# Moving the y1 stores and the layer-1 stripe loads from the sync queue to the scalar queue, leaving the weight-sum pipeline to the sync queue, and splitting the second-layer evictions

A Trainium2 kernel in raw Bass, reviewed for correctness before it was run.

## The reference

~~~python
import numpy as np
import jax
import jax.numpy as jnp
def _softmax(x, axis=-1):
    return jax.nn.softmax(x, axis=axis)
def _gelu(x):
    return jax.nn.gelu(x, approximate=True)
def _silu(x):
    return jax.nn.silu(x)
def _sigmoid(x):
    return jax.nn.sigmoid(x)
def _layernorm(x, axis=-1, eps=1e-05):
    m = jnp.mean(x, axis=axis, keepdims=True)
    v = jnp.var(x, axis=axis, keepdims=True)
    return (x - m) / jnp.sqrt(v + eps)
def _scatter_add(tgt, idx, src, axis=0):
    return tgt.at[idx].add(src)
def _segment_sum(src, seg, n):
    return jax.ops.segment_sum(src, seg, n)
kernel_name = 'mk_gnn_preln_d1_gnn_r8_fece94'
def setup_inputs(seed: int=0):
    np.random.seed(seed)
    _w = jnp.asarray
    def _rec_inputs():
        import jax
        import jax.numpy as jnp
        _gk = jax.random.key(seed)
        x = -6.415e-05 + 1 * jax.random.normal(jax.random.fold_in(_gk, 1), (1250, 1024), jnp.float32)
        _s = jax.random.randint(jax.random.fold_in(_gk, 2), (20000,), 0, 1250, jnp.int32)
        _d = jax.random.randint(jax.random.fold_in(_gk, 3), (20000,), 0, 1250, jnp.int32)
        _loop = jnp.arange(1250, dtype=jnp.int32)
        src = jnp.concatenate([_s, _d, _loop])
        dst = jnp.concatenate([_d, _s, _loop])
        _o = jnp.argsort(dst, stable=True)
        src = src[_o]
        dst = dst[_o]
        return (x, src, dst)
    x, src, dst = _rec_inputs()
    def _L0_gnn_setup():
        import jax, jax.numpy as jnp
        import numpy as np
        N_NODES = 1250
        N_EDGES = 10000
        D = 1024
        def _sage_sum(h, src, dst, Ws, Wn, b):
            h_neigh = jax.ops.segment_sum(h[src], dst, num_segments=N_NODES)
            return h @ Ws + h_neigh @ Wn + b
        key = jax.random.key(seed)
        ks = jax.random.split(key, 8)
        s = 1.0 / np.sqrt(D)
        x = jax.random.normal(ks[0], (N_NODES, D), dtype=jnp.float32)
        edge_index = jax.random.randint(ks[1], (2, N_EDGES), 0, N_NODES, dtype=jnp.int32)
        Ws1 = jax.random.normal(ks[2], (D, D), dtype=jnp.float32) * s
        Wn1 = jax.random.normal(ks[3], (D, D), dtype=jnp.float32) * s
        b1 = jnp.zeros((D,), dtype=jnp.float32)
        Ws2 = jax.random.normal(ks[4], (D, D), dtype=jnp.float32) * s
        Wn2 = jax.random.normal(ks[5], (D, D), dtype=jnp.float32) * s
        b2 = jnp.zeros((D,), dtype=jnp.float32)
        return {'x': x, 'edge_index': edge_index, 'Ws1': Ws1, 'Wn1': Wn1, 'b1': b1, 'Ws2': Ws2, 'Wn2': Wn2, 'b2': b2}
    _L0_gnn_all = _L0_gnn_setup()
    _L0_gnn_in = {k: v for k, v in _L0_gnn_all.items() if k in ('Ws1', 'Wn1', 'b1', 'Ws2', 'Wn2', 'b2')}
    del _L0_gnn_all
    return {'x': x, 'src': src, 'dst': dst, 'L0_gnn_Ws1': _L0_gnn_in['Ws1'], 'L0_gnn_Wn1': _L0_gnn_in['Wn1'], 'L0_gnn_b1': _L0_gnn_in['b1'], 'L0_gnn_Ws2': _L0_gnn_in['Ws2'], 'L0_gnn_Wn2': _L0_gnn_in['Wn2'], 'L0_gnn_b2': _L0_gnn_in['b2']}
def reference(x, src, dst, L0_gnn_Ws1, L0_gnn_Wn1, L0_gnn_b1, L0_gnn_Ws2, L0_gnn_Wn2, L0_gnn_b2):
    import jax
    import jax.numpy as jnp
    def _L0_gnn_ref(x, edge_index, Ws1, Wn1, b1, Ws2, Wn2, b2):
        import jax, jax.numpy as jnp
        import numpy as np
        N_NODES = 1250
        N_EDGES = 10000
        D = 1024
        def _sage_sum(h, src, dst, Ws, Wn, b):
            h_neigh = jax.ops.segment_sum(h[src], dst, num_segments=N_NODES)
            return h @ Ws + h_neigh @ Wn + b
        src, dst = (edge_index[0], edge_index[1])
        h = _sage_sum(x, src, dst, Ws1, Wn1, b1)
        h = _sage_sum(h, src, dst, Ws2, Wn2, b2)
        return h
    edge_index = jnp.stack([src, dst])
    h = jnp.maximum(_layernorm(x, axis=-1), 0.0)
    x = x + _L0_gnn_ref(h, edge_index, L0_gnn_Ws1, L0_gnn_Wn1, L0_gnn_b1, L0_gnn_Ws2, L0_gnn_Wn2, L0_gnn_b2)
    return x
_drawn_inputs = setup_inputs
def setup_inputs(seed=0):
    import zlib
    import numpy as np
    out = dict(_drawn_inputs(seed))
    spreads = {'L0_gnn_b1': (0.0, 0.8), 'L0_gnn_b2': (0.0, 0.8)}
    factors = {}
    for name, (base, spread) in spreads.items():
        noise = np.random.default_rng([zlib.crc32(name.encode()), seed]).standard_normal(out[name].shape)
        drawn = base * np.exp(spread * noise) if base else spread * noise
        out[name] = jnp.asarray(drawn.astype(out[name].dtype))
    for name, factor in factors.items():
        out[name] = (out[name] * factor).astype(out[name].dtype)
    return out
~~~

## The kernel before

This version passed the check below.

Parts that the change does not touch are left out, as marked.

~~~python
import concourse.bass as bass
from concourse import mybir
from contextlib import ExitStack
F32 = mybir.dt.float32
F32R = mybir.dt.float32r
F16 = mybir.dt.float16
I32 = mybir.dt.int32
ALU = mybir.AluOpType
ACT = mybir.ActivationFunctionType
P = 128
N = 1250
D = 1024
E = 41250
KF = D // P
NT = -(-N // P)
LAST = N - (NT - 1) * P
NPAD = NT * P
HALF = D // 2
HI, LO = 0, 1
PRODUCTS = ((HI, HI), (HI, LO), (LO, HI))
CH = ((0, 416), (416, 416), (832, 418))
WIN = 16
NW = NPAD // WIN
WPT = P // WIN
ROW = 5
ROWX = 16
EROWS = E // ROW
SAMPLE = 3
EP = 125
EPP = E // EP
RPP = EPP // ROW
NSAMP = RPP // SAMPLE
KEY = WIN + 2
ANY = 8
NCOL = NT * WIN
GROUP = 3
NG = -(-NW // GROUP)
HOT = 4
NS = NW // 2
SPW = WPT // 2
SLAB_LAG = 6
EPS = 1e-5
EARLY = 8
LEAD, SPAN = 0, 80
LO_LAG = 8
HOT_AHEAD = 3
KB = KF // 2
MB = NT // 2
ROWS2 = MB * P
LEFT = {1: ((0, 0), (1, 1), ALU.add), 2: ((1, 0), (1, 1), ALU.add), 3: ((0, 0),), 4: ((1, 1),),
        5: ((0, 0), (0, 1), ALU.add), 6: ((1, 0), (0, 0), ALU.subtract), 7: ((0, 1), (1, 1), ALU.subtract)}
RIGHT = {1: ((0, 0), (1, 1), ALU.add), 2: ((0, 0),), 3: ((0, 1), (1, 1), ALU.subtract), 4: ((1, 0), (0, 0), ALU.subtract),
         5: ((1, 1),), 6: ((0, 0), (0, 1), ALU.add), 7: ((1, 0), (1, 1), ALU.add)}
TARGETS = {1: ((0, 0, ALU.add), (1, 1, ALU.add)), 2: ((1, 0, ALU.add), (1, 1, ALU.subtract)),
           3: ((0, 1, ALU.add), (1, 1, ALU.add)), 4: ((0, 0, ALU.add), (1, 0, ALU.add)),
           5: ((0, 0, ALU.subtract), (0, 1, ALU.add)), 6: ((1, 1, ALU.add),), 7: ((0, 0, ALU.add),)}
SEQUENCE = (("s", 3), ("s", 6), ("y", 7), ("s", 7), ("y", 4), ("s", 4), ("y", 1), ("s", 1), ("y", 5), ("s", 5),
            ("y", 2), ("s", 2), ("y", 3), ("y", 6))
STEPS = len(SEQUENCE) * KB
PARTIALS = len(SEQUENCE) * MB
BANKS2 = (6, 7, 0, 1, 2, 3, 4, 5)
PREP = 5
QUARTERS = ((0, 0), (1, 1), (0, 1), (1, 0))
SUMS = (1, 3, 6, 4, 7)
BATCHES = tuple((what, k) for what in ("s", "y") for k in range(KB))
NSUMS = len(BATCHES) * len(SUMS)
PARTS = 2 * (KF - 1)
LOAD_AT = 2
def new_left(p):
    return p == 0 or SEQUENCE[p - 1][1] != SEQUENCE[p][1]
def left_number(p, k):
    return sum(new_left(q) for q in range(p)) * KB - (not new_left(p)) * KB + k
def left_is_sum(p):
    return len(LEFT[SEQUENCE[p][1]]) == 3
def right_is_sum(p):
    return len(RIGHT[SEQUENCE[p][1]]) == 3
def left_sums(p):
    return sum(KB for q in range(p + 1) if new_left(q) and left_is_sum(q))
def right_sums(n):
    return sum(right_is_sum(q // KB) for q in range(n))
def sum_of(n):
    what, m = SEQUENCE[n // KB]
    return BATCHES.index((what, n % KB)) * len(SUMS) + SUMS.index(m)
def prepared(part):
    return [i for i in range(NSUMS) if 1 + i * PARTS // NSUMS == part]
def evictions():
    seen = set()
    for p, (what, m) in enumerate(SEQUENCE):
        blocks = [(what, row, col) for row, col, _ in TARGETS[m]]
        for i in range(MB):
            for row, col, op in TARGETS[m]:
                yield p, i, row, col, op, "ACT" if what == "y" and (what, row, col) not in seen else "DVE"
        seen.update(blocks)
def evicted(engine, g):
    return sum(e[5] == engine and e[0] * MB + e[1] <= g for e in evictions())
def writes_of(what, row, col, i):
    seen, found = {"ACT": 0, "DVE": 0}, []
    for p, j, r, c, _, engine in evictions():
        seen[engine] += 1
        if (SEQUENCE[p][0], r, c, j) == (what, row, col, i):
            found.append((p, engine, seen[engine]))
    return found
def up(size):
    return -(-size // 32) * 32
def rows_of(t):
    return LAST if t == NT - 1 else P
def group_of(w):
# ... lines 108 to 110 left out
def slab_sequence():
    for i in (*range(EARLY, NT - 2), (NT - 2, NT - 1), (NT, NT + 1), *range(NT + 2, 2 * NT - 2)):
        tiles = i if isinstance(i, tuple) else (i,)
        yield from (("y1", tile, k) for k in range(KF) for tile in tiles)
    a, b = 2 * NT - 2, 2 * NT - 1
    yield from (("y1", i, k) for i in (a, b) for k in (5, 6))
    yield from (("y1", i, k) for i in (a, b) for k in (7, 0, 1, 2, 3, 4))
def first_slab(i):
    return 5 if i >= 2 * NT - 2 else 0
def last_slab(i):
    return 4 if i >= 2 * NT - 2 else KF - 1
def stage1_order():
    order, w = [], 0
    for n, slab in enumerate(slab_sequence()):
        order.append(slab)
        while w < NW and LEAD + (group_of(w) + 1) * GROUP * SPAN // NW <= n:
            order.append(("count", w))
            w += 1
    return order[:-12] + [("check",)] + order[-12:]
def y1_ends():
    events = stage1_order()
    return {max(p for p, e in enumerate(events) if e[:2] == ("y1", i)): i for i in range(EARLY, 2 * NT)}
def sync_order():
    ends = y1_ends()
    yield ("windows", EARLY - 1)
    for p, event in enumerate(stage1_order()):
        if event[:2] == ("y1", NT - 1):
            yield ("slab", event[2])
            if event[2] == 2:
                yield ("windows", EARLY)
        if event == ("y1", 2 * NT - 1, 6):
            yield ("w_st", 0)
        if p in ends:
            yield ("y1", ends[p])
            if ends[p] == NT - 1:
                yield ("windows", EARLY + 1)
def scalar_order():
    ends = y1_ends()
    slabs = [p for p, event in enumerate(stage1_order()) if event[:2] == ("y1", NT - 1)]
    for p, event in enumerate(stage1_order()):
        if p in ends:
            yield ("y1", ends[p])
        if event[0] == "count" and last_of_group(event[1]):
            yield ("count", group_of(event[1]))
        if p - SLAB_LAG in slabs:
            yield ("slab", slabs.index(p - SLAB_LAG))
def vector_order():
    yield from (("hot", u) for u in range(HOT_AHEAD))
    slabs = [p for p, event in enumerate(stage1_order()) if event[:2] == ("y1", NT - 1)]
    for p, event in enumerate(stage1_order()):
        if event[0] == "count" and event[1] % 2 == 0 and event[1] // 2 + HOT_AHEAD < NS:
            yield ("hot", event[1] // 2 + HOT_AHEAD)
        if p - LO_LAG in slabs:
            yield ("slab", slabs.index(p - LO_LAG))
def gnn_kernel(nc, x, src, dst, ws1, wn1, b1, ws2, wn2, b2, out):
    edge_rows = nc.dram_tensor("edge_rows", (EROWS + P + 3, ROWX), F16, kind="Internal").ap()
    y1_dram = nc.dram_tensor("y1_dram", (N, D), F32, kind="Internal").ap()
    sums_dram = nc.dram_tensor("sums_dram", (NSUMS, P, 2, HALF), F32, kind="Internal").ap()
    ctx = ExitStack()
    with ctx:
# ... lines 171 to 173 left out
        def sem(name):
            return ctx.enter_context(nc.semaphore(name))
# ... lines 176 to 178 left out
        HT = at("HT", [P, 2, KF, NPAD], F32R, 0)
        AT = at("AT", [P, NT, NPAD], F32R, AT0)
        xin = at("xin", [P, NT, D], F32, AT0)
        hbuf = at("hbuf", [P, 2, D], F32, AT0 + NT * D * 4)
        W = at("W", [P, KF, 2, HALF], F32R, W0)
# ... lines 184 to 187 left out
        HOT_END = o
# ... lines 189 to 248 left out
        PS = ctx.enter_context(nc.psum_tensor("PS", [P, 8, 512], F32))
        PSF = PS[:, :, :].rearrange("p b n -> p (b n)")
# ... lines 251 to 278 left out
        COUNT_BANKS = (4, 5)
        ACH = ((0, 4), (4, 4), (8, 2))
        CHBANK = ((0, 1, 2), (3, 4, 5))
        def h1_block(row, col, k):
            return h1T[:, col * KB + k, row * ROWS2:(row + 1) * ROWS2]
        def result(what, row, col, i):
            return (s2 if what == "s" else y2)[:, row * MB + i, col * HALF:(col + 1) * HALF]
        def wait_step(engine, n):
            p, k = divmod(n, KB)
            if k == KB - 1:
                engine.wait_ge(tile_done, (p + 1) * MB)
            else:
                engine.wait_ge(step_done, p * (KB - 1) + k + 1)
        block = ctx.enter_context(nc.Block())
        @block.sync
        def _(sp):
            def slab_used(k):
                if k == KF - 1:
                    sp.wait_ge(y1_done, NT)
                else:
                    sp.wait_ge(w_used, k + 1)
            def load_w(m, half, k):
                sp.dma_start(W_raw[:, k, LO, :],
                             m[k * P:(k + 1) * P, half * HALF:(half + 1) * HALF]).then_inc(w_raw[k], 16)
            def load_x_tile(t):
                r = rows_of(t)
                sp.dma_start(xin[:r, t, :], x[t * P:t * P + r, :]).then_inc(x_in_t[t], 16)
            sp.dma_start(xin[:, 0, 0:HALF], x[0:P, 0:HALF]).then_inc(x_in_first, 16)
# ... lines 307 to 321 left out
            sp.dma_start(edge_rows[0:EROWS, :].rearrange("(p r) c -> p (r c)", p=EP),
                         edge_f16[:, :, :].rearrange("p r c -> p (r c)")).then_inc(rows_saved, 16)
            def load_windows(a):
                _, rows = nc.values_load_multi_w_load_instructions(
                    row_i[0:1, a * WPT:(a + 1) * WPT], engines=(mybir.EngineType.SP,), min_val=0, max_val=EROWS,
                    skip_runtime_bounds_check_because="a count of sampled edges times 3, less 3 and at least 0: at most EROWS - 3")
                for j in range(WPT):
                    sp.dma_start(window_edges[:, a * WPT + j, :],
                                 edge_rows[bass.ds(rows[j], P), :]).then_inc(windows_in[a], 16)
            def save_y1(i):
                (half, t), r = divmod(i, NT), rows_of(i % NT)
                sp.wait_ge(y1_freed, Y1_BANKS + i + 1)
                sp.dma_start(y1_dram[t * P:t * P + r, half * HALF:(half + 1) * HALF],
                             y1_out[:r, i % 2, :]).then_inc(y1_saved[i % 2], 16)
            save_y1(0)
            sp.wait_ge(rows_saved, 32)
            sp.wait_ge(row_found, 1)
            for i in range(1, EARLY):
                load_windows(i - 1)
                save_y1(i)
            def load_w_st(j):
                sp.dma_start(W_st_raw[:, LO, :, :],
                             ws1[:, j * P:(j + 1) * P].rearrange("(k p) c -> p k c", p=P)).then_inc(wst_in, 16)
            for what, n in sync_order():
                if what == "slab":
                    slab_used(n)
                    load_w(wn1, 1, n)
                elif what == "w_st":
                    sp.wait_ge(w_used, KF - 1 + 2)
                    load_w_st(0)
                elif what == "windows":
                    load_windows(n)
                else:
                    save_y1(n)
            sp.wait_ge(flag_ready, 1)
            redo = sp.value_load(flag[0:1, 0:1], min_val=0, max_val=1)
            with sp.If(redo != 0):
                sp.wait_ge(counts_saved, NG)
                for t in range(NT):
                    sp.wait_ge(g_saved, t + 1)
                    sp.dma_start(AT[:, :, t * P:(t + 1) * P].bitcast(F32), any_cols[:, :, :]).then_inc(g_written, 16)
            def quarter(what, row, col, k, to):
                return sp.dma_start(to, (ws2 if what == "s" else wn2)[row * HALF + k * P:row * HALF + (k + 1) * P,
                                                                      col * HALF:(col + 1) * HALF])
            def load_quarters(batch):
                what, k = BATCHES[batch]
                sp.wait_ge(prep_summed, batch * len(SUMS))
                for q, (row, col) in enumerate(QUARTERS):
                    quarter(what, row, col, k, quarters[:, q, :]).then_inc(quarter_in[q], 16)
            def store_sums(part):
                for i in prepared(part):
                    sp.wait_ge(prep_lo, i + 1)
                    sp.dma_start(sums_dram[i, :, :, :], prep[:, i % PREP, :, :].bitcast(F32)).then_inc(prep_stored[i % PREP], 16)
                    batch, q = divmod(i, len(SUMS))
                    if q == LOAD_AT and batch + 1 < len(BATCHES):
                        load_quarters(batch + 1)
            for j in range(KF):
                if j:
                    sp.wait_ge(wst_used, j)
                    load_w_st(j)
                    store_sums(2 * j - 1)
                sp.wait_ge(y1_saved[0], NT * 16)
                sp.wait_ge(y1_saved[1], NT * 16)
                if j:
                    sp.wait_ge(h1_done, j)
                sp.dma_start(y_st_raw[:, LO, 0:NT - 1, :],
                             y1_dram[0:(NT - 1) * P, j * P:(j + 1) * P].rearrange("(s p) c -> p s c", p=P)).then_inc(yst_in, 16)
                sp.dma_start(y_st_raw[:LAST, LO, NT - 1, :],
                             y1_dram[(NT - 1) * P:N, j * P:(j + 1) * P]).then_inc(yst_in, 16)
                if j:
                    store_sums(2 * j)
                else:
                    load_quarters(0)
            def load_right(n):
                if n >= KB:
                    wait_step(sp, n - KB)
                elif n == KB - 1:
                    sp.wait_ge(h1_done, KF)
                if right_is_sum(n // KB):
                    sp.dma_start(right[:, KB - 1 - n % KB, :, :].bitcast(F32), sums_dram[sum_of(n), :, :, :]).then_inc(right_in[n % KB], 16)
                else:
                    what, m = SEQUENCE[n // KB]
                    quarter(what, *RIGHT[m][0], n % KB, right_sum[:, KB - 1 - n % KB, LO, :]).then_inc(right_in[n % KB], 16)
            def load_x(half, t):
                r = rows_of(t)
                sp.dma_start(s2[:r, t, half * HALF:(half + 1) * HALF],
                             x[t * P:t * P + r, half * HALF:(half + 1) * HALF]).then_inc(x2_in[half], 16)
            for i in range(PREP):
                sp.wait_ge(prep_stored[i], 16 * (NSUMS // PREP))
            for n in range(KB - 1):
                load_right(n)
            sp.wait_ge(wst_used, KF)
            for half in (1, 0):
                sp.dma_start(b2_sb[:, half, :], b2[half * HALF:(half + 1) * HALF].partition_broadcast(P)).then_inc(b2_in, 16)
# ... lines 416 to 422 left out
            for half in range(2):
                for t in range(NT):
                    r = rows_of(t)
                    sp.wait_ge(out_ready, half * NT + t + 1)
                    sp.dma_start(out[t * P:t * P + r, half * HALF:(half + 1) * HALF],
# ... lines 428 to 430 left out
        def _(pool):
# ... lines 432 to 437 left out
            nc.gpsimd.memset(unused[:, 0:1], 0.0).then_inc(hot_free, 2 * HOT)
            nc.gpsimd.memset(unused[:, 2:3], 0.0).then_inc(y1_freed, Y1_BANKS)
            nc.gpsimd.memset(unused[:, 3:4], 0.0).then_inc(h1_freed, 3 + 1)
            nc.gpsimd.memset(ident[:, :], 0.0).then_inc(pool_self, 1)
# ... lines 442 to 490 left out
            def prepare_sum(i):
# ... lines 492 to 494 left out
                if i >= PREP:
                    pool.wait_ge(prep_stored[i % PREP], 16 * (i // PREP))
                nc.gpsimd.tensor_tensor(prep_sum[:, i % PREP, LO, :], quarters[:, QUARTERS.index(a), :],
                                        quarters[:, QUARTERS.index(b), :], op).then_inc(prep_summed, 1)
            def prepare_low(i):
                pool.wait_ge(prep_hi, i + 1)
                nc.gpsimd.tensor_tensor(prep[:, i % PREP, LO, :], prep_sum[:, i % PREP, LO, :], prep[:, i % PREP, HI, :].bitcast(F32),
                                        ALU.subtract).then_inc(prep_lo, 1)
            for i in range(NSUMS):
# ... lines 504 to 506 left out
            for i in range(NSUMS - 2, NSUMS):
                prepare_low(i)
            pool.wait_ge(h1_done, 1)
            nc.gpsimd.memset(h1T[:, :, N:NPAD], 0.0).then_inc(h1_padded, 1)
            def add_bias(t):
                r = rows_of(t)
                pool.wait_ge(b2_in, 32)
                pool.wait_ge(x2_in[0], 16 * NT)
# ... lines 515 to 517 left out
            for n in range(STEPS):
                (p, k), m = divmod(n, KB), SEQUENCE[n // KB][1]
                if new_left(p) and left_is_sum(p):
                    wait_step(pool, n - KB)
                    a, b, op = LEFT[m]
                    pool.wait_ge(h1_freed, 1 + 3 + 3 * (KB if a[1] == b[1] == 0 else KF))
                    nc.gpsimd.tensor_tensor(left_sum[:, k, LO, :], h1_block(*a, k), h1_block(*b, k), op).then_inc(left_summed, 1)
                if 3 * KB <= n < 3 * KB + NT:
                    add_bias(n - 3 * KB)
        @block.scalar
        def _(act):
            def w_high(n, k):
                act.wait_ge(w_raw[k], 16 * (n // KF + 1))
                nc.scalar.activation(W[:, k, HI, :], W_raw[:, k, LO, :], ACT.Copy).then_inc(w_hi, 1)
            def save_y1(i):
                r = rows_of(i % NT)
                act.wait_ge(y1_done, i + 1)
                if i >= 2:
                    act.wait_ge(y1_saved[i % 2], 16 * (i // 2))
                nc.scalar.activation(y1_out[:r, i % 2, :], PS[:r, BR1 + i % Y1_BANKS, :], ACT.Copy).then_inc(y1_freed, 1)
            def transposed_high(t):
                r, b = rows_of(t), 2 * (t % 2)
                act.wait_ge(h_turned, t + 1)
                nc.scalar.activation(HT[:, HI, :, t * P:t * P + r],
                                     PSF[:, b * 512:b * 512 + D].rearrange("p (k c) -> p k c", k=KF)[:, :, 0:r],
                                     ACT.Copy).then_inc(ht_hi, 1)
            def normalize(t):
                r = rows_of(t)
                act.wait_ge(norm_ready, t + 1)
                if t >= 2:
                    act.wait_ge(h_turned, t - 1)
                nc.scalar.activation(hbuf[:r, t % 2, :], xin[:r, t, :], ACT.Relu, bias=norm[:r, t % 2, 0:1],
                                     scale=norm[:r, t % 2, 1:2]).then_inc(h_ready, 1)
            act.wait_ge(warm, 1)
            nc.scalar.activation(unused[:, 6:7], unused[:, 5:6], ACT.Relu)
            w_high(0, 0)
# ... lines 554 to 561 left out
            transposed_high(1)
            w_high(6, 6)
            w_high(7, 7)
            normalize(2)
            for t in range(2, NT):
                transposed_high(t)
                save_y1(t - 2)
                if t + 1 < NT:
                    normalize(t + 1)
            def w_st_high(j):
                act.wait_ge(wst_in, 16 * j + 16)
                nc.scalar.activation(W_st[:, HI, :, :], W_st_raw[:, LO, :, :], ACT.Copy).then_inc(wst_hi, 1)
            def save_counts(g):
                n = min(GROUP, NW - g * GROUP)
                act.wait_ge(hot_free, 2 * HOT + g * GROUP + n)
                nc.scalar.activation(
                    AT[:, :, g * GROUP * WIN:(g * GROUP + n) * WIN].rearrange("p c (w d) -> p c w d", w=n),
                    PS[:, COUNT_BANKS[g % 2], 0:n * NCOL].rearrange("p (w c d) -> p c w d", w=n, c=NT),
                    ACT.Copy, accum_out=degree[:, g:g + 1]).then_inc(counts_saved, 1)
            for what, n in scalar_order():
                if what == "slab":
                    w_high(KF + n, n)
                elif what == "count":
                    save_counts(n)
                else:
                    if n == 2 * NT - 1:
                        w_st_high(0)
                    save_y1(n)
            act.wait_ge(flag_ready, 1)
            redo = act.value_load(flag[0:1, 0:1], min_val=0, max_val=1)
            with act.If(redo != 0):
                for t in range(NT):
                    act.wait_ge(g_counts, t + 1)
                    if t:
                        act.wait_ge(g_written, 16 * t)
                    nc.scalar.activation(any_cols[:, :, :], PSF[:, 0:NT * P].rearrange("p (c d) -> p c d", c=NT),
                                         ACT.Copy).then_inc(g_saved, 1)
            def y_st_high(j):
                act.wait_ge(yst_in, 32 * j + 32)
                nc.scalar.activation(y_st[:, HI, 0:NT - 1, :], y_st_raw[:, LO, 0:NT - 1, :], ACT.Copy).then_inc(yst_hi, 1)
                nc.scalar.activation(y_st[:LAST, HI, NT - 1, :], y_st_raw[:LAST, LO, NT - 1, :], ACT.Copy).then_inc(yst_hi, 1)
            def h1_save(j, parity):
                act.wait_ge(h1_done, j + 1)
                for c, (o_, w_) in enumerate(CH):
                    nc.scalar.activation(h1T[:, bass.ds(j, 1), o_:o_ + w_], PS[:, CHBANK[parity][c], 0:w_].unsqueeze(1),
                                         ACT.Identity, bias=b1_sb[:, bass.ds(j, 1)]).then_inc(h1_freed, 1)
            act.wait_ge(consts_in, 16)
            y_st_high(0)
            def prepare_high(part):
                for i in prepared(part):
                    act.wait_ge(prep_summed, i + 1)
                    nc.scalar.activation(prep[:, i % PREP, HI, :], prep_sum[:, i % PREP, LO, :], ACT.Copy).then_inc(prep_hi, 1)
            for j in range(KF - 1):
                w_st_high(j + 1)
                prepare_high(2 * j + 1)
                y_st_high(j + 1)
                h1_save(j, j % 2)
                prepare_high(2 * j + 2)
            def evict(p):
                for q, i, row, col, _, engine in evictions():
                    if q == p and engine == "ACT":
                        g = p * MB + i
                        act.wait_ge(tile_done, g + 1)
                        if (row, col) == (1, 1):
                            act.wait_ge(x2_biased[0], NT)
                        nc.scalar.activation(result("y", row, col, i), PS[:, BANKS2[g % 8], :], ACT.Copy).then_inc(act_evicted, 1)
            def y2_split_high(half, t):
                r = rows_of(t)
                act.wait_ge(left_summed, left_sums(10 if half == 0 else len(SEQUENCE) - 1))
                act.wait_ge(dve_evicted, writes_of("y", t // MB, half, t % MB)[-1][2])
                nc.scalar.activation(y2_high[:r, 1 - half, t, :], y2[:r, t, half * HALF:(half + 1) * HALF],
                                     ACT.Copy).then_inc(y2_hi, 1)
            act.wait_ge(h1_padded, 1)
            for i in range(PREP):
                act.wait_ge(prep_stored[i], 16 * (NSUMS // PREP))
            for n in range(STEPS):
                (p, k), m = divmod(n, KB), SEQUENCE[n // KB][1]
                if n == KB:
                    h1_save(KF - 1, 1)
                if new_left(p):
                    if left_is_sum(p):
                        act.wait_ge(left_summed, left_sums(p) - KB + k + 1)
                        whole = left_sum[:, k, LO, :]
                    else:
                        if n >= KB:
                            wait_step(act, n - KB)
                        act.wait_ge(h1_freed, 1 + 3 + 3 * (KF if n >= KB else KB))
                        whole = h1_block(*LEFT[m][0], k)
                    nc.scalar.activation(left[:, k, HI, :], whole, ACT.Copy).then_inc(left_hi, 1)
                if not right_is_sum(p):
                    act.wait_ge(right_in[k], 16 * (p + 1))
                    nc.scalar.activation(right[:, KB - 1 - k, HI, :], right_sum[:, KB - 1 - k, LO, :], ACT.Copy).then_inc(right_hi, 1)
                if k == 2 and n >= KB:
                    evict(p - 1)
                if 11 * KB <= n < 11 * KB + NT:
                    y2_split_high(0, n - 11 * KB)
            evict(len(SEQUENCE) - 1)
            for t in range(NT):
                y2_split_high(1, t)
        @block.vector
        def _(dve):
            count = [0]
            def chain(ins):
                ins.then_inc(dve_self, 1)
                count[0] += 1
                dve.wait_ge(dve_self, count[0])
            def statistics(t):
                r = rows_of(t)
                if t == 0:
                    dve.wait_ge(x_in_first, 16)
# ... lines 672 to 681 left out
            def low_of_h(t):
                r, b = rows_of(t), 2 * (t % 2)
                dve.wait_ge(ht_hi, t + 1)
                nc.vector.tensor_tensor(
                    HT[:, LO, :, t * P:t * P + r],
                    PSF[:, b * 512:b * 512 + D].rearrange("p (k c) -> p k c", k=KF)[:, :, 0:r],
                    HT[:, HI, :, t * P:t * P + r].bitcast(F32), ALU.subtract).then_inc(ht_lo, 1)
            def cast_edges():
                dve.wait_ge(edges_in, 32)
                nc.vector.tensor_scalar(src_parts[:, 0, :], edge_ints[:, 0, :], P - 1, None, ALU.bitwise_and).then_inc(src_split, 1)
                nc.vector.tensor_scalar(src_parts[:, 1, :], edge_ints[:, 0, :], P.bit_length() - 1, None,
                                        ALU.logical_shift_right).then_inc(src_split, 1)
                def column(part):
                    return edge_f16[:, :, part * ROW:(part + 1) * ROW]
                nc.vector.tensor_copy(column(2), edge_ints[:, 1, :].rearrange("p (r c) -> p r c", c=ROW)).then_inc(edges_cast, 1)
# ... lines 697 to 752 left out
            with dve.If(redo != 0):
# ... lines 754 to 758 left out
                for t in range(NT):
# ... lines 760 to 768 left out
                    with dve.Fori(0, RPP // 2) as pair:
                        for q in range(2 * ROW):
                            odd, i = divmod(q, ROW)
                            dve.wait_ge(g_free, pair * (2 * ROW) + (t * EPP + q + 1))
                            nc.vector.tensor_scalar(any_m[:EP, q % 2, :], iota_m[:EP, :, 0],
# ... lines 774 to 776 left out
            for j in range(KF):
                dve.wait_ge(wst_hi, j + 1)
                nc.vector.tensor_tensor(W_st[:, LO, :, :], W_st_raw[:, LO, :, :], W_st[:, HI, :, :].bitcast(F32),
                                        ALU.subtract).then_inc(wst_lo, 1)
                dve.wait_ge(yst_hi, 2 * j + 2)
                nc.vector.tensor_tensor(y_st[:, LO, 0:NT - 1, :], y_st_raw[:, LO, 0:NT - 1, :],
                                        y_st[:, HI, 0:NT - 1, :].bitcast(F32), ALU.subtract).then_inc(yst_lo, 1)
                nc.vector.tensor_tensor(y_st[:LAST, LO, NT - 1, :], y_st_raw[:LAST, LO, NT - 1, :],
                                        y_st[:LAST, HI, NT - 1, :].bitcast(F32), ALU.subtract).then_inc(yst_lo, 1)
            def add_bias(t):
                r = rows_of(t)
                dve.wait_ge(b2_in, 32)
                dve.wait_ge(x2_in[1], 16 * NT)
                nc.vector.tensor_tensor(s2[:r, t, HALF:D], s2[:r, t, HALF:D], b2_sb[:r, 1, :], ALU.add).then_inc(x2_biased[1], 1)
            done = [0]
            def evict(p):
                what = SEQUENCE[p][0]
                for q, i, row, col, op, engine in evictions():
                    if q == p and engine == "DVE":
                        g, t = p * MB + i, row * MB + i
                        r = rows_of(t) if what == "s" else P
                        earlier = [w for w in writes_of(what, row, col, i) if w[0] < p]
                        if earlier:
                            dve.wait_ge(dve_evicted if earlier[-1][1] == "DVE" else act_evicted, earlier[-1][2])
                        else:
                            dve.wait_ge(x2_biased[col], t + 1)
                        dve.wait_ge(tile_done, g + 1)
                        dve.wait_ge(act_evicted, evicted("ACT", g))
# ... lines 805 to 807 left out
            def y2_split_low(half, t):
                r, c = rows_of(t), slice(half * HALF, (half + 1) * HALF)
                dve.wait_ge(y2_hi, half * NT + t + 1)
                nc.vector.tensor_tensor(y2_low[:r, t, c], y2[:r, t, c], y2_high[:r, 1 - half, t, :].bitcast(F32),
                                        ALU.subtract).then_inc(y2_lo, 1)
            for n in range(STEPS):
                (p, k), m = divmod(n, KB), SEQUENCE[n // KB][1]
                if n == KB:
                    for t in range(NT):
                        add_bias(t)
                if new_left(p):
                    dve.wait_ge(left_hi, left_number(p, k) + 1)
                    whole = left_sum[:, k, LO, :] if left_is_sum(p) else h1_block(*LEFT[m][0], k)
                    nc.vector.tensor_tensor(left[:, k, LO, :], whole, left[:, k, HI, :].bitcast(F32),
                                            ALU.subtract).then_inc(left_lo, 1)
                if not right_is_sum(p):
                    dve.wait_ge(right_hi, n - right_sums(n) + 1)
                    nc.vector.tensor_tensor(right[:, KB - 1 - k, LO, :], right_sum[:, KB - 1 - k, LO, :],
                                            right[:, KB - 1 - k, HI, :].bitcast(F32), ALU.subtract).then_inc(right_lo, 1)
                if k == 2 and n >= KB:
                    evict(p - 1)
                if 11 * KB <= n < 11 * KB + NT:
                    y2_split_low(0, n - 11 * KB)
            evict(len(SEQUENCE) - 1)
            for t in range(NT):
                y2_split_low(1, t)
            for half in range(2):
                for t in range(NT):
                    g, r = PARTIALS + half * NT + t, rows_of(t)
                    c = s2[:r, t, half * HALF:(half + 1) * HALF]
                    dve.wait_ge(dve_evicted, done[0])
                    dve.wait_ge(tile_done, g + 1)
                    nc.vector.tensor_tensor(c, c, PS[:r, BANKS2[g % 8], :], ALU.add).then_inc(out_ready, 1)
        @block.tensor
        def _(pe):
            def count_window(w):
                g, col, (u, e) = group_of(w), w % GROUP * NCOL, divmod(w, 2)
                pe.wait_ge(hot_ready, u + 1)
                if w % GROUP == 0 and g >= 2:
                    pe.wait_ge(counts_saved, g - 1)
                for i in range(ROW):
# ... lines 849 to 851 left out
            def slab_products(bank, t, k, first, last):
                r = rows_of(t)
                for m, (a, b) in enumerate(PRODUCTS):
                    ins = nc.tensor.matmul(PS[:r, bank, :], HT[:, a, k, t * P:t * P + r], W[:, k, b, :],
                                           start=first and m == 0, stop=last and m == 2)
                return ins
            def y1_products(i, k, first, last):
                (half, t), bank = divmod(i, NT), BR1 + i % Y1_BANKS
                if first:
                    pe.wait_ge(y1_freed, i + 1)
                    pe.wait_ge(ht_lo, t + 1)
                if t == 0:
# ... lines 864 to 925 left out
            def feature_tile(j, parity, dt):
# ... lines 927 to 929 left out
                for k in range(KF):
                    for m, (a, b) in enumerate(PRODUCTS):
                        for c, (o_, w_) in enumerate(CH):
                            ins = nc.tensor.matmul(PS[:, banks[c], 0:w_], W_st[:, a, k, :], HT[:, b, k, o_:o_ + w_],
                                                   start=k == 0 and m == 0, stop=False)
                ins.then_inc(wst_used, 1)
                pe.wait_ge(yst_lo, j * 2 + 2)
                for s in range(NT):
                    r = rows_of(s)
                    for part in (HI, LO):
                        for c, (o_, w_) in enumerate(CH):
                            ins = nc.tensor.matmul(PS[:, banks[c], 0:w_], y_st[:r, part, s, :].bitcast(dt),
                                                   AT[:r, s, o_:o_ + w_].bitcast(dt),
                                                   start=False, stop=s == NT - 1 and part == LO)
                ins.then_inc(h1_done, 1)
            def bank_free(g):
                if g < 8:
                    if g >= 2:
                        pe.wait_ge(h1_freed, 1 + 3 + 3 * (KF if BANKS2[g] > 2 else KF - 1))
                elif g - 8 < PARTIALS:
                    pe.wait_ge(act_evicted, evicted("ACT", g - 8))
                    pe.wait_ge(dve_evicted, evicted("DVE", g - 8))
                else:
                    pe.wait_ge(out_ready, g - 8 - PARTIALS + 1)
# ... lines 954 to 993 left out
def kernel(x, src, dst, L0_gnn_Ws1, L0_gnn_Wn1, L0_gnn_b1, L0_gnn_Ws2, L0_gnn_Wn2, L0_gnn_b2):
# ... lines 995 to 999 left out
    for name, a in (("x", x), ("src", src), ("dst", dst), ("ws1", L0_gnn_Ws1), ("wn1", L0_gnn_Wn1), ("b1", L0_gnn_b1),
# ... lines 1001 to 1003 left out
        args.append(nc.dram_tensor(name + "_in", a.shape, mybir.dt.from_np(a.dtype), kind="ExternalInput").ap())
    args.append(nc.dram_tensor("out_0", (N, D), F32, kind="ExternalOutput").ap())
# ... lines 1006 to 1009 left out
~~~

## The change

The change takes the per-tile work off the sync engine's queue. The scalar engine, which copies each y1 tile out of PSUM, now also issues its store to `y1_dram`, and it issues the `W_st_raw` and `y_st_raw` loads beside the copies that consume them. The sync engine is then free to run the quarter loads and `sums_dram` stores of the weight sums back to back, in 13 parts instead of 14. In the second layer, the first two tiles of each product are evicted before the operand splits of step `k == 2`, so that the tensor engine gets its banks back sooner.

~~~diff
--- before.py
+++ after.py
@@ -63,9 +63,9 @@
 QUARTERS = ((0, 0), (1, 1), (0, 1), (1, 0))
 SUMS = (1, 3, 6, 4, 7)
 BATCHES = tuple((what, k) for what in ("s", "y") for k in range(KB))
 NSUMS = len(BATCHES) * len(SUMS)
-PARTS = 2 * (KF - 1)
+PARTS = 2 * (KF - 1) - 1
 LOAD_AT = 2
 def new_left(p):
     return p == 0 or SEQUENCE[p - 1][1] != SEQUENCE[p][1]
 def left_number(p, k):
@@ -139,12 +139,10 @@
             if event[2] == 2:
                 yield ("windows", EARLY)
         if event == ("y1", 2 * NT - 1, 6):
             yield ("w_st", 0)
-        if p in ends:
-            yield ("y1", ends[p])
-            if ends[p] == NT - 1:
-                yield ("windows", EARLY + 1)
+        if p in ends and ends[p] == NT - 1:
+            yield ("windows", EARLY + 1)
 def scalar_order():
     ends = y1_ends()
     slabs = [p for p, event in enumerate(stage1_order()) if event[:2] == ("y1", NT - 1)]
     for p, event in enumerate(stage1_order()):
@@ -327,33 +325,23 @@
                     skip_runtime_bounds_check_because="a count of sampled edges times 3, less 3 and at least 0: at most EROWS - 3")
                 for j in range(WPT):
                     sp.dma_start(window_edges[:, a * WPT + j, :],
                                  edge_rows[bass.ds(rows[j], P), :]).then_inc(windows_in[a], 16)
-            def save_y1(i):
-                (half, t), r = divmod(i, NT), rows_of(i % NT)
-                sp.wait_ge(y1_freed, Y1_BANKS + i + 1)
-                sp.dma_start(y1_dram[t * P:t * P + r, half * HALF:(half + 1) * HALF],
-                             y1_out[:r, i % 2, :]).then_inc(y1_saved[i % 2], 16)
-            save_y1(0)
             sp.wait_ge(rows_saved, 32)
             sp.wait_ge(row_found, 1)
-            for i in range(1, EARLY):
-                load_windows(i - 1)
-                save_y1(i)
-            def load_w_st(j):
-                sp.dma_start(W_st_raw[:, LO, :, :],
-                             ws1[:, j * P:(j + 1) * P].rearrange("(k p) c -> p k c", p=P)).then_inc(wst_in, 16)
+            for a in range(EARLY - 1):
+                load_windows(a)
+            def load_w_st():
+                sp.dma_start(W_st_raw[:, LO, :, :], ws1[:, 0:P].rearrange("(k p) c -> p k c", p=P)).then_inc(wst_in, 16)
             for what, n in sync_order():
                 if what == "slab":
                     slab_used(n)
                     load_w(wn1, 1, n)
                 elif what == "w_st":
                     sp.wait_ge(w_used, KF - 1 + 2)
-                    load_w_st(0)
-                elif what == "windows":
+                    load_w_st()
+                else:
                     load_windows(n)
-                else:
-                    save_y1(n)
             sp.wait_ge(flag_ready, 1)
             redo = sp.value_load(flag[0:1, 0:1], min_val=0, max_val=1)
             with sp.If(redo != 0):
                 sp.wait_ge(counts_saved, NG)
@@ -374,25 +362,11 @@
                     sp.dma_start(sums_dram[i, :, :, :], prep[:, i % PREP, :, :].bitcast(F32)).then_inc(prep_stored[i % PREP], 16)
                     batch, q = divmod(i, len(SUMS))
                     if q == LOAD_AT and batch + 1 < len(BATCHES):
                         load_quarters(batch + 1)
-            for j in range(KF):
-                if j:
-                    sp.wait_ge(wst_used, j)
-                    load_w_st(j)
-                    store_sums(2 * j - 1)
-                sp.wait_ge(y1_saved[0], NT * 16)
-                sp.wait_ge(y1_saved[1], NT * 16)
-                if j:
-                    sp.wait_ge(h1_done, j)
-                sp.dma_start(y_st_raw[:, LO, 0:NT - 1, :],
-                             y1_dram[0:(NT - 1) * P, j * P:(j + 1) * P].rearrange("(s p) c -> p s c", p=P)).then_inc(yst_in, 16)
-                sp.dma_start(y_st_raw[:LAST, LO, NT - 1, :],
-                             y1_dram[(NT - 1) * P:N, j * P:(j + 1) * P]).then_inc(yst_in, 16)
-                if j:
-                    store_sums(2 * j)
-                else:
-                    load_quarters(0)
+            load_quarters(0)
+            for part in range(1, PARTS + 1):
+                store_sums(part)
             def load_right(n):
                 if n >= KB:
                     wait_step(sp, n - KB)
                 elif n == KB - 1:
@@ -529,13 +503,16 @@
             def w_high(n, k):
                 act.wait_ge(w_raw[k], 16 * (n // KF + 1))
                 nc.scalar.activation(W[:, k, HI, :], W_raw[:, k, LO, :], ACT.Copy).then_inc(w_hi, 1)
             def save_y1(i):
-                r = rows_of(i % NT)
+                (half, t), r = divmod(i, NT), rows_of(i % NT)
                 act.wait_ge(y1_done, i + 1)
                 if i >= 2:
                     act.wait_ge(y1_saved[i % 2], 16 * (i // 2))
                 nc.scalar.activation(y1_out[:r, i % 2, :], PS[:r, BR1 + i % Y1_BANKS, :], ACT.Copy).then_inc(y1_freed, 1)
+                act.wait_ge(y1_freed, Y1_BANKS + i + 1)
+                act.dma_start(y1_dram[t * P:t * P + r, half * HALF:(half + 1) * HALF],
+                              y1_out[:r, i % 2, :]).then_inc(y1_saved[i % 2], 16)
             def transposed_high(t):
                 r, b = rows_of(t), 2 * (t % 2)
                 act.wait_ge(h_turned, t + 1)
                 nc.scalar.activation(HT[:, HI, :, t * P:t * P + r],
@@ -567,8 +544,22 @@
                 transposed_high(t)
                 save_y1(t - 2)
                 if t + 1 < NT:
                     normalize(t + 1)
+            def load_w_st(j):
+                act.wait_ge(wst_used, j)
+                act.dma_start(W_st_raw[:, LO, :, :],
+                              ws1[:, j * P:(j + 1) * P].rearrange("(k p) c -> p k c", p=P)).then_inc(wst_in, 16)
+            def load_y_st(j):
+                if j:
+                    act.wait_ge(h1_done, j)
+                else:
+                    act.wait_ge(y1_saved[0], NT * 16)
+                    act.wait_ge(y1_saved[1], NT * 16)
+                act.dma_start(y_st_raw[:, LO, 0:NT - 1, :],
+                              y1_dram[0:(NT - 1) * P, j * P:(j + 1) * P].rearrange("(s p) c -> p s c", p=P)).then_inc(yst_in, 16)
+                act.dma_start(y_st_raw[:LAST, LO, NT - 1, :],
+                              y1_dram[(NT - 1) * P:N, j * P:(j + 1) * P]).then_inc(yst_in, 16)
             def w_st_high(j):
                 act.wait_ge(wst_in, 16 * j + 16)
                 nc.scalar.activation(W_st[:, HI, :, :], W_st_raw[:, LO, :, :], ACT.Copy).then_inc(wst_hi, 1)
             def save_counts(g):
@@ -604,23 +595,26 @@
                 act.wait_ge(h1_done, j + 1)
                 for c, (o_, w_) in enumerate(CH):
                     nc.scalar.activation(h1T[:, bass.ds(j, 1), o_:o_ + w_], PS[:, CHBANK[parity][c], 0:w_].unsqueeze(1),
                                          ACT.Identity, bias=b1_sb[:, bass.ds(j, 1)]).then_inc(h1_freed, 1)
+            load_y_st(0)
             act.wait_ge(consts_in, 16)
             y_st_high(0)
             def prepare_high(part):
                 for i in prepared(part):
                     act.wait_ge(prep_summed, i + 1)
                     nc.scalar.activation(prep[:, i % PREP, HI, :], prep_sum[:, i % PREP, LO, :], ACT.Copy).then_inc(prep_hi, 1)
             for j in range(KF - 1):
+                load_w_st(j + 1)
+                prepare_high(2 * j + 1)
                 w_st_high(j + 1)
-                prepare_high(2 * j + 1)
+                load_y_st(j + 1)
+                h1_save(j, j % 2)
                 y_st_high(j + 1)
-                h1_save(j, j % 2)
                 prepare_high(2 * j + 2)
-            def evict(p):
+            def evict(p, tiles):
                 for q, i, row, col, _, engine in evictions():
-                    if q == p and engine == "ACT":
+                    if q == p and i in tiles and engine == "ACT":
                         g = p * MB + i
                         act.wait_ge(tile_done, g + 1)
                         if (row, col) == (1, 1):
                             act.wait_ge(x2_biased[0], NT)
@@ -637,8 +631,10 @@
             for n in range(STEPS):
                 (p, k), m = divmod(n, KB), SEQUENCE[n // KB][1]
                 if n == KB:
                     h1_save(KF - 1, 1)
+                if k == 2 and n >= KB:
+                    evict(p - 1, range(2))
                 if new_left(p):
                     if left_is_sum(p):
                         act.wait_ge(left_summed, left_sums(p) - KB + k + 1)
                         whole = left_sum[:, k, LO, :]
@@ -651,12 +647,12 @@
                 if not right_is_sum(p):
                     act.wait_ge(right_in[k], 16 * (p + 1))
                     nc.scalar.activation(right[:, KB - 1 - k, HI, :], right_sum[:, KB - 1 - k, LO, :], ACT.Copy).then_inc(right_hi, 1)
                 if k == 2 and n >= KB:
-                    evict(p - 1)
+                    evict(p - 1, range(2, MB))
                 if 11 * KB <= n < 11 * KB + NT:
                     y2_split_high(0, n - 11 * KB)
-            evict(len(SEQUENCE) - 1)
+            evict(len(SEQUENCE) - 1, range(MB))
             for t in range(NT):
                 y2_split_high(1, t)
         @block.vector
         def _(dve):
@@ -788,12 +784,12 @@
                 dve.wait_ge(b2_in, 32)
                 dve.wait_ge(x2_in[1], 16 * NT)
                 nc.vector.tensor_tensor(s2[:r, t, HALF:D], s2[:r, t, HALF:D], b2_sb[:r, 1, :], ALU.add).then_inc(x2_biased[1], 1)
             done = [0]
-            def evict(p):
+            def evict(p, tiles):
                 what = SEQUENCE[p][0]
                 for q, i, row, col, op, engine in evictions():
-                    if q == p and engine == "DVE":
+                    if q == p and i in tiles and engine == "DVE":
                         g, t = p * MB + i, row * MB + i
                         r = rows_of(t) if what == "s" else P
                         earlier = [w for w in writes_of(what, row, col, i) if w[0] < p]
                         if earlier:
@@ -814,8 +810,10 @@
                 (p, k), m = divmod(n, KB), SEQUENCE[n // KB][1]
                 if n == KB:
                     for t in range(NT):
                         add_bias(t)
+                if k == 2 and n >= KB:
+                    evict(p - 1, range(2))
                 if new_left(p):
                     dve.wait_ge(left_hi, left_number(p, k) + 1)
                     whole = left_sum[:, k, LO, :] if left_is_sum(p) else h1_block(*LEFT[m][0], k)
                     nc.vector.tensor_tensor(left[:, k, LO, :], whole, left[:, k, HI, :].bitcast(F32),
@@ -824,12 +822,12 @@
                     dve.wait_ge(right_hi, n - right_sums(n) + 1)
                     nc.vector.tensor_tensor(right[:, KB - 1 - k, LO, :], right_sum[:, KB - 1 - k, LO, :],
                                             right[:, KB - 1 - k, HI, :].bitcast(F32), ALU.subtract).then_inc(right_lo, 1)
                 if k == 2 and n >= KB:
-                    evict(p - 1)
+                    evict(p - 1, range(2, MB))
                 if 11 * KB <= n < 11 * KB + NT:
                     y2_split_low(0, n - 11 * KB)
-            evict(len(SEQUENCE) - 1)
+            evict(len(SEQUENCE) - 1, range(MB))
             for t in range(NT):
                 y2_split_low(1, t)
             for half in range(2):
                 for t in range(NT):
~~~

## The check

The check is the build for the chip, then a run in the instruction-level simulator with its race detector on. The run must end, and the outputs must be finite and agree with the reference within bounds. The ways it can end:

A. it passes
B. a data race: two accesses to the same memory (SBUF, PSUM or DRAM) that nothing orders, a PSUM bank conflict among them
C. a semaphore race: a wait that different increments can meet, or an increment or clear that is not ordered with a wait and can change what the wait sees
D. deadlock or hang: instructions wait on each other for ever, whether the build finds the cycle, the simulator stops, or the run times out
E. NaN or inf turns up in an output or on the way
F. wrong values: finite, but they differ from the reference by more than the check allows
G. a read of memory that was never written or still holds another tile's data, or an access out of bounds
H. the build refuses the kernel: no space, an operand or instruction that the hardware rules do not allow, or a check of the builder such as low-precision accumulation
I. the chip stops the program with an error

## The review, before the run

**y1 stores.** ACT writes `y1_out[i % 2]` and waits `y1_freed >= Y1_BANKS + i + 1`, its own completion plus the Pool seed. Then it issues the store. Reuse waits `y1_saved[i % 2] >= 16 * (i // 2)`, which is exactly the number of earlier stores of that parity. `load_y_st(0)` waits `NT * 16` on both semaphores, and ten stores per parity give 160. Safe.

**W_st.** `load_w_st(j+1)` waits `wst_used >= j+1`. That covers the PE reads of both halves and, through `wst_lo`, the DVE reads. `w_st_high(j)` was awaited earlier, so `wst_in` has one load outstanding. Load 0 stays on SP behind `w_used >= 9`. Safe.

**y_st.** `load_y_st(j+1)` waits `h1_done >= j+1`, which follows `yst_lo` and `yst_hi`. The count of 32 per trip matches two DMAs. `y_st_high(j+1)` also follows that wait, so overwriting HI is safe.

**Deadlock in the feature loop.** Tile j needs `w_st_high(j)` and `y_st_high(j)`, both from trip j-1 or before the loop. Its banks need `h1_save(j-2)`. Of the feature tiles, ACT waits only on tile j in trip j, so there is no cycle between ACT and the tiles.

**Parts.** `1 + i * 13 // 40` gives 1 to 13: 0–3, then threes, ending with 37–39. ACT calls parts 1 to 14, and the last is empty. SP stores 1 to 13, so each `prep_stored` still reaches 128. Quarter batch b is loaded after store 5b-3, before sum 5b needs it. No cycle is visible.

**Evictions.** Tiles 0–1 then 2–4 keep each engine's order, so the numbers from `writes_of` and `evicted` hold. ACT's early eviction waits on `tile_done` of the previous product and on `x2_biased[0]`, neither of which needs step (p, 2). DVE waits on ACT but ACT's evictions do not wait on DVE. Safe.

**Windows.** They now run without the y1 pacing. `rows_saved` and `row_found` still precede them, and each goes to its own columns.

**Weight-sum buffers at the end of stage 1: least trusted.** Before, `load_quarters(0)` followed `sp.wait_ge(y1_saved[0], NT * 16)` and its partner. Those proved that PE had finished with `W`. Now it follows only the `flag_ready` branch, and its own wait is `prep_summed >= 0`, which is empty.

`stage1_order` puts `check` before the last twelve slabs, so `flag_ready` does not cover them. They read `W` slabs 7, 0, 1, 2, 3, 4. SP's latest wait on this traffic is `w_used >= 9`, which frees only slabs 5 and 6.

The layout lines are hidden, but sizes suggest aliasing. HT takes 81920 bytes per partition and AT 51200. During the feature tiles h1T (40960), `W_st` (8192), `y_st` (10240), `prep` (20480) and `quarters` (8192) must also fit. The sum is 221184 of the 229376 active bytes that the Trainium skill's SBUF page gives. So the 32768 bytes of `W` must be reused. The `w_used` wait puts `W_st` on slabs 5–6.

Slabs 0–4 are 20480 bytes, exactly `prep` and also exactly `left`. ACT waits for `prep_stored` before writing `left`, as if the two overlap. `quarters` would then naturally start in slab 7. If `y_st` took slabs 0–4 alone, the rest would scarcely fit.

With such a layout the quarter DMA, or Pool's `prepare_sum(0)` behind `quarter_in`, writes bytes that PE may still be reading for the last two y1 tiles. No visible wait on SP or Pool closes this. A hidden Pool wait or another placement could; the hot buffers would be free by `flag_ready`.

**Later aliases.** `load_right` still follows all `prep_stored`, slot 0 still waits `h1_done >= KF`, and `b2_sb` still waits `wst_used >= KF`. Safe.

**Numerics.** The arithmetic is unchanged.

Chances: A 0.27, B 0.64, C 0.02, D 0.03, E 0.005, F 0.02, G 0.005, H 0.01, I 0.00.

Forecast: B

## The result

The version failed with a data race.

~~~text
RaceCondition: Single-core race (core 0)
WRITE(prep_sum_87) without proper synchronization with prior op READ(W_53) which is PE instruction #970, but this WRITE is only synchronized with PE instructions through #947.
Prior Instruction I-6313 :  PE Matmult out=[dt.float32@PS_set+3584:[[4096, 98], [1, 512]]] in=[dt.float32r@W_53_set+512:[[8192, 128], [1, 512]], dt.float32r@HT_49_set+1152:[[20480, 128], [1, 98]]] start_tensor_calc=False stop_tensor_calc=False tile_size=(128, 128) tile_position=(0, 0) 
Current Instruction I-1215 :  PL TensorTensor wait:S[quarter_in_1]>=16 out=[dt.float32@prep_sum_87_set+512:[[5120, 128], [1, 512]]] in=[dt.float32@quarters_88_set:[[2048, 128], [1, 512]], dt.float32@quarters_88_set+512:[[2048, 128], [1, 512]]] op=AluOpType.add  update:S[prep_summed]++1
~~~

## The repair

A later version passed the same check. Against the failing version:

~~~diff
--- before.py
+++ after.py
@@ -468,18 +468,19 @@
                     pool.wait_ge(quarter_in[QUARTERS.index(block_)], 16 * (batch + 1))
                 if i >= PREP:
                     pool.wait_ge(prep_stored[i % PREP], 16 * (i // PREP))
                 nc.gpsimd.tensor_tensor(prep_sum[:, i % PREP, LO, :], quarters[:, QUARTERS.index(a), :],
                                         quarters[:, QUARTERS.index(b), :], op).then_inc(prep_summed, 1)
             def prepare_low(i):
                 pool.wait_ge(prep_hi, i + 1)
                 nc.gpsimd.tensor_tensor(prep[:, i % PREP, LO, :], prep_sum[:, i % PREP, LO, :], prep[:, i % PREP, HI, :].bitcast(F32),
                                         ALU.subtract).then_inc(prep_lo, 1)
+            pool.wait_ge(y1_done, 2 * NT)
             for i in range(NSUMS):
                 prepare_sum(i)
                 if i >= 2:
                     prepare_low(i - 2)
             for i in range(NSUMS - 2, NSUMS):
                 prepare_low(i)
             pool.wait_ge(h1_done, 1)
             nc.gpsimd.memset(h1T[:, :, N:NPAD], 0.0).then_inc(h1_padded, 1)
             def add_bias(t):
~~~

## Why

**What was removed.** The first weight-sum batch was ordered after stage 1 only through the sync queue. Before the change, SP's loop over `j` ran `sp.wait_ge(y1_saved[0], NT * 16)` and `sp.wait_ge(y1_saved[1], NT * 16)` before it reached `load_quarters(0)`. The last y1 stores follow ACT's copies, and those wait for `y1_done`. So Pool, which waits for the quarters, inherited the end of every y1 matmul.

The change moved the y1 stores and these waits to ACT (`load_y_st(0)`). On SP, the last wait before `load_quarters(0)`, apart from those in the redo branch, is now `sp.wait_ge(flag_ready, 1)`. Its own `sp.wait_ge(prep_summed, batch * len(SUMS))` asks for 0 when `batch` is 0.

**The current instruction.**
- `prep_sum` has 5 × 2 × 512 = 5120 elements per partition, so offset 512 is slot 0, LO.
- The inputs are quarters 0 and 1, and `quarter_in_1>=16` means batch 0.
- Together these give `prepare_sum(0)`.

**The prior instruction.**
- 98 rows is `LAST`, so `t` is 9.
- HT offset 1152 is 9 × 128, so it is HI with `k` 0.
- W offset 512 is slab 0, LO.
- This is therefore the (HI, LO) product.

**Where it stands in the order.** `stage1_order` puts `check` before the last twelve slabs. Those are tile 18 with k = 7, 0, 1, 2, 3, 4, then tile 19 with the same. The (HI, LO) product of tile 19 at k = 0 is matmul 18 + 3 + 2 = 23 after the check. The message says #970 against #947, a gap of exactly 23. That fits #947 being the last check instruction, which Pool knows of through `flag_ready`, SP and the quarter DMA. Which instruction #947 is remains an inference.

Tile 9 also has `t` 9 and reads slab 0, but `slab_used(0)` on SP already waits `w_used` before slab 0 is reloaded.

**Which buffer overlaps.** The tool reports `prep_sum_87` overlapping `W_53`. Equal offsets of 512 and a reader of the LO part suggest that slot 0 lies on slab 0, but the placement lines are left out. By the shown Pool loop, up to three sums (i = 0, 1, 2) could be written before `prepare_low(0)` waits for `prep_hi`. ACT raises `prep_hi` only after `load_y_st(0)`, which does wait for the saves. The tool names only the first of the three.

**The repair.** The one added line is `pool.wait_ge(y1_done, 2 * NT)`, before Pool's first `prepare_sum`. ACT's `act.wait_ge(y1_done, i + 1)` shows that the count is one per finished tile, so 20 means that all y1 products are done. Pool's writes are then ordered after the last read of `W`. This is a real ordering edge and not a way of hiding the report. The later prep work hangs on Pool: ACT waits `prep_summed`, and SP's stores wait `prep_lo`.

The repair leaves SP's `load_quarters(0)` where it was, and the version passes. So the quarter DMA itself did not collide with those reads.

**What had nothing to do with it.** The new `PARTS`, ACT's `W_st` loads, the unpaced windows and the split evictions all stay unchanged in the passing version.

## On a chip

It could do harm: nothing on the chip holds Pool back from overwriting `W` while TensorE still reads it, and the architecture overview of the Trainium skill calls unsynchronised concurrent access to one memory a real hazard. If Pool won, the last y1 tiles would be multiplied by weight sums in place of low weight parts, giving finite wrong values and no error. Whether Pool would in fact win that timing was not run.

## The review in hindsight

The review named the cause and the letter. The deciding step was to ask what the deleted waits had proved: "Those proved that PE had finished with `W`." It then found that the new place has no cover beyond `flag_ready` and `w_used >= 9`, that `prep_summed >= 0` is empty, and that the check precedes the last twelve slabs. Summing the buffer sizes made reuse of the `W` bytes necessary although the layout lines were left out. The guess that `prep` lies on slabs 0–4 fits the tool's offsets.

One part did not hold. It wrote that "`quarters` would then naturally start in slab 7" and offered the quarter DMA as an equal candidate. The repaired version leaves that DMA unguarded against the same reads and passes, so only Pool's write raced. The review listed `prepare_sum(0)` as the second possibility, so the conclusion stands.

It could also have bounded the exposure: `prepare_low(0)` needs `prep_hi`, which ACT raises only after `load_y_st(0)`, so at most sums 0 to 2 were open.

## What to carry to other kernels

When work moves from one engine's queue to another, list every wait that moves with it, and ask which instructions left behind relied on that wait for a different buffer. Follow the first use of each reused region back to the last read of its old contents, and check that the chain of semaphores covers the tail after any early flag. A wait whose threshold is 0 on the first trip orders nothing on that trip. Put the missing wait on the engine that makes the conflicting write, as the repair did on Pool.
